# A change to a kernel

A Trainium2 kernel in raw Bass. Each change is traced through the code before it is run; then its result is given, and at the end why.

## The inputs

From the reference program:

~~~python
kernel_name = 'mk_hybrid_d2_jaxref_r8_728a81'
~~~

The reference program's inputs, by name, type and shape:

~~~text
L0_attn_a_x: float32 [2, 1024, 128]
L0_attn_a_W_qkv: float32 [128, 384]
L0_attn_a_b_qkv: float32 [384]
L0_attn_a_A_qkv: float32 [128, 8]
L0_attn_a_B_qkv: float32 [8, 384]
L0_attn_a_W_proj: float32 [128, 128]
L0_attn_a_b_proj: float32 [128]
L0_attn_a_A_proj: float32 [128, 8]
L0_attn_a_B_proj: float32 [8, 128]
L0_attn_b_w_attn: float32 [384, 128]
L0_attn_b_b_attn: float32 [384]
L0_attn_b_w_proj: float32 [128, 128]
L0_attn_b_b_proj: float32 [128]
L0_ffn_W_r: float32 [128, 128]
L0_ffn_W_k: float32 [128, 128]
L0_ffn_W_v: float32 [128, 128]
L0_ffn_mu_r: float32 [128]
L0_ffn_mu_k: float32 [128]
L1_attn_a_W_in: float32 [192, 128]
L1_attn_a_W_gate: float32 [192, 128]
L1_attn_a_conv_w: float32 [192, 1, 4]
L1_attn_a_conv_b: float32 [192]
L1_attn_a_W_out: float32 [128, 192]
L1_attn_a_rg_in_w: float32 [192, 192]
L1_attn_a_rg_in_b: float32 [192]
L1_attn_a_rg_gate_w: float32 [192, 192]
L1_attn_a_rg_gate_b: float32 [192]
L1_attn_a_forget_lambda: float32 [192]
L1_attn_a_mlp_gate_w: float32 [192, 128]
L1_attn_a_mlp_up_w: float32 [192, 128]
L1_attn_a_mlp_down_w: float32 [128, 192]
L1_attn_a_norm1_w: float32 [128]
L1_attn_a_norm2_w: float32 [128]
L1_attn_b_Wq: float32 [128, 128]
L1_attn_b_bq: float32 [128]
L1_attn_b_Wk: float32 [128, 128]
L1_attn_b_bk: float32 [128]
L1_attn_b_Wv: float32 [128, 128]
L1_attn_b_bv: float32 [128]
L1_attn_b_Wo: float32 [128, 128]
L1_attn_b_bo: float32 [128]
L1_ffn_Wqkv: float32 [6, 128, 3072]
L1_ffn_q_scale: float32 [6, 64]
L1_ffn_k_scale: float32 [6, 64]
L1_ffn_Wo: float32 [6, 1024, 128]
L1_ffn_ln_g: float32 [6, 128]
L1_ffn_ln_b: float32 [6, 128]
L1_ffn_W1: float32 [6, 128, 682]
L1_ffn_b1: float32 [6, 682]
L1_ffn_W2: float32 [6, 341, 128]
L1_ffn_b2: float32 [6, 128]
~~~

## The kernel

This version passes the check below. Parts that the changes do not touch are left out, as marked.

~~~python
from contextlib import ExitStack, contextmanager
import numpy as np
import concourse.bass as bass
from concourse import mybir
F32, F32R, BF16 = mybir.dt.float32, mybir.dt.float32r, mybir.dt.bfloat16
ACT = mybir.ActivationFunctionType
ALU = mybir.AluOpType
AX = mybir.AxisListType
B, N, C = 2, 1024, 128
TILES = B * N // 128
BT = N // 128
PAD = 32
XW = PAD + N + 32
# ... lines 14 to 16 left out
HEADS, HD = 16, 8
HGROUPS = B * HEADS // 4
PAIRS = 8
QC = 96
# ... lines 21 to 23 left out
INNER = 341
# ... lines 25 to 48 left out
    slot, first = i // 8 % 4, i % 32 == 0
# ... lines 50 to 63 left out
    scale = (base[None, :] ** power[:, None]).astype(np.float32)
    scale = np.concatenate([scale, scale], -1)
# ... lines 66 to 73 left out
def build(nc, I, out):
    ctx = ExitStack()
    def sb(name, shape, dt=F32):
# ... lines 77 to 83 left out
    def stage(*names):
        sems = [sem(n) for n in names]
        with nc.Block() as block:
            yield (block, *sems)
        numbers = sorted(s.num for s in sems)
        while numbers:
            n = next((n for n in range(1, len(numbers)) if numbers[n] != numbers[0] + n), len(numbers))
            nc.gpsimd.sem_clear(range(numbers[0], numbers[0] + n))
            numbers = numbers[n:]
        nc.all_engine_barrier()
    def linker(eng, s):
        count = [0]
# ... lines 96 to 101 left out
    PS = ctx.enter_context(nc.psum_tensor("PS", [128, 8, 512], F32))
# ... lines 103 to 105 left out
        at = size = 0
    arena = XT = wbuf = causal_kq = causal_qk = None
    def cut(n, at=None):
        if at is not None:
            Cut.at = at
        a = arena[:, Cut.at:Cut.at + n]
        Cut.at += n
        assert Cut.at <= Cut.size, Cut.at
        return a
    ident = sb("ident", [128, 128])
    ident_b = sb("ident_b", [128, 128], BF16)
    ones = sb("ones", [128, 128])
    consts = sb("consts", [128, 4])
    eps_ap, rms_eps, ln256 = (consts[:, n:n + 1] for n in range(3))
    stats = sb("stats", [128, TILES, 6])
# ... lines 121 to 127 stand in the diff
        Room.uses += 1
        with ExitStack() as room:
            wbuf = room.enter_context(nc.sbuf_tensor(f"wbuf_{Room.uses}", [128, 2080], F32))
# ... lines 131 to 220 left out
    def channel_mix():
        w_r, w_k, w_v = (wbuf[:, 128 * n:128 * n + 128] for n in range(3))
# ... lines 223 to 231 left out
        with stage("mixed", "made", "kmm", "kact", "kdone", "rmm", "vmm", "rdone", "vlink") as (
# ... lines 233 to 265 left out
            def _(pe):
# ... lines 267 to 279 left out
                for k in range(4):
# ... lines 281 to 283 left out
                    for t in range(4):
                        last = nc.tensor.matmul(PS[:, 4 + k % 2, 128 * t:128 * t + 128], ka[:, 512 * k + 128 * t:512 * k + 128 * t + 128],
                                                w_v, start=True, stop=True)
                    last.then_inc(vmm, 1)
    def full_attention(kind):
        with workspace(18000) as room:
            attend(kind, room)
    def attend(kind, room):
        causal = kind == "causal"
        lora = kind == "lora"
# ... lines 294 to 300 stand in the diff
        neg_max = [cut(8).bitcast(BF16) for _ in range(2)]
        rden = cut(16)
        nothing = cut(64).bitcast(BF16)
# ... lines 304 to 306 left out
        high = [rounded(f"high{m}", [128, 512]) for m in range(2)]
# ... lines 308 to 334 left out
        def first_query(hf, kt):
            return 128 * (kt - 4 * hf) if causal and kt >= 4 * hf else 0
        steps = [(hf, kt) for hf in range(2) for kt in range(8) if not causal or kt < 4 * hf + 4]
        STEPS = len(steps)
        ALL = HGROUPS * STEPS
# ... lines 340 to 351 left out
        def last_step(half):
            return half // 2 * STEPS + (second if half % 2 == 0 else STEPS) - 1
# ... lines 354 to 368 left out
        number = {name: n for n, name in enumerate(order)}
# ... lines 370 to 372 left out
        with stage("delta", "weights", "spread_made", "grouped", "b_spread", "biases", "full", "free4", "free5", "free7", "made_first", "made", "preset", "vb_ready",
# ... lines 374 to 377 left out
            def need(eng, s, value):
                if value > 0:
                    eng.wait_ge(s, value)
            def filled(eng, *name):
                n = number[name]
                eng.wait_ge(full, n + 1)
                return PS[:, RING[n % 3], :], free[n % 3]
            def taken(eng, *name):
                n = number[name]
                eng.wait_ge(free[n % 3], n // 3 + 1)
# ... lines 388 to 426 left out
            def _(pe):
# ... lines 428 to 455 left out
                def scores(u):
# ... lines 457 to 461 left out
                    masked, first_q = causal and kt >= 4 * hf, first_query(hf, kt)
                    q, k = operand["q"][i % 3], operand["k"][i % 3]
                    for h in range(2):
                        at = 32 * (2 * (u % 2) + h)
# ... lines 466 to 470 left out
                def mask_scores(u):
                    hf, kt = steps[u // 2 % STEPS]
                    if causal and kt >= 4 * hf:
                        first_q = first_query(hf, kt)
                        for h in range(2):
# ... lines 476 to 498 stand in the diff
                            piece(name[1], name[2])
                            continue
                        if name[0] == "rows":
# ... lines 502 to 522 left out
                for t in range(START, ALL + 3):
                    for slot, (g, couple) in enumerate(couples_at(t)):
# ... lines 525 to 530 left out
                        if couple:
                            mask_maximum(g, couple)
                        if 0 <= t < ALL:
# ... lines 534 to 540 stand in the diff
                def evacuate(g, f):
                    n, half = PIECES[f]
                    c = 4 * (n == "k") + g % 4
# ... lines 544 to 548 left out
                    bank, bank_free = filled(act, "piece", g, f)
# ... lines 550 to 552 left out
                def rows(half):
                    bank, bank_free = filled(act, "rows", half)
                    need(act, rows_in, 64 * (half - 1))
                    nc.scalar.copy(max_rows[half % 2][:, :], bank[0:16, 0:128]).then_inc(bank_free, 1)
                def out_half(half):
                    act.wait_ge(pv_done, last_step(half) + 1)
                    if half >= 2:
                        act.wait_ge(full, number["out", half - 2] + 1)
                    nc.scalar.copy(OT[half % 2], PS[:, 6, :]).then_inc(o_ev, 1)
# ... lines 562 to 570 stand in the diff
                for t in range(START, ALL + 3):
                    for half in range(2 * HGROUPS):
                        if last_step(half) + 2 == t:
# ... lines 574 to 677 left out
    def rg_lru():
# ... lines 679 to 684 left out
        at = [0]
# ... lines 686 to 703 left out
        for m, p, n, lo in PLACES:
# ... lines 705 to 723 left out
        number = {name: n for n, name in enumerate(order)}
# ... lines 725 to 728 left out
        with stage(*names) as (block, full, free0, free1, free2, free3, free4, free5, free6, free7, padded, alink, dlink, sp_y, sq1, rs1, h_ready,
# ... lines 730 to 732 left out
            def filled(eng, *name):
                n = number[name]
                eng.wait_ge(full, n + 1)
                return PS[:, n % 8, :], free[n % 8]
# ... lines 737 to 889 left out
            def _(dve):
# ... lines 891 to 960 left out
                for k in MAINS:
                    bank, _ = filled(dve, "y", k)
                    xs = x_tok[:, 4 * k:4 * k + 4, :].rearrange("p t c -> p (t c)")
                    nc.vector.tensor_tensor(xs, bank, xs, ALU.add)
    def window_layers():
        room = ExitStack()
# ... lines 967 to 976 stand in the diff
        kT = [own(f"kT{m}", [128, XW]) for m in range(2)]
        qT = [own(f"qT{m}", [128, QW]) for m in range(2)]
        kT_b = [own(f"kT_b{m}", [128, XW], BF16) for m in range(2)]
        qT_b = [own(f"qT_b{m}", [128, QW], BF16) for m in range(2)]
        V = [own(f"V{m}", [128, CHUNKS, 256]) for m in range(2)]
        oT = [own(f"oT{m}", [128, QW]) for m in range(2)]
        PT = [own(f"PT{m}", [128, 2, 3 * QC]) for m in range(2)]
        log_den = own("log_den", [128, 3 * QC])
# ... lines 985 to 995 stand in the diff
        R = own("R", [128, 2, QC], BF16)
        max_parts = [own(f"max_parts{g}", [128, 32], BF16) for g in range(2)]
        norms2 = [own(f"norms2_{m}", [128, 16]) for m in range(2)]
        inv_norm = [own(f"inv_norm{m}", [128, 16]) for m in range(2)]
# ... lines 1000 to 1006 stand in the diff
        GROUPS = (range(0, 5), range(5, 11))
        STEPS = ((0, (0, 1, 2)), (0, (3, 4)), (1, (5, 6, 7)), (1, (8, 9, 10)))
        def present(l, b, p):
# ... lines 1010 to 1014 left out
        def late_names(l, b, p, slot):
            a, bb, oo, yy, ff = present(l, b, p)
# ... lines 1017 to 1039 left out
        def fill(l, b, p, name):
            if isinstance(l, int):
                return IN_FIRST[b, p, name] if l == 0 else N0 + K * (DEPTH - 1) + IN_TAIL[b, p, name]
            return l * K + (N0 - K + IN_LAYER[b, p, name])
# ... lines 1044 to 1051 left out
        def need(eng, s, value):
            if not (isinstance(value, int) and value <= 0):
                eng.wait_ge(s, value)
# ... lines 1055 to 1063 left out
                position(DEPTH, 0, p)
        def item(l, b, p):
            return l * 16 + (8 * b + p)
# ... lines 1067 to 1084 stand in the diff
            def taken(eng, l, b, p, name):
                need(eng, free[bank_of(l, b, p, name)], before(l, b, p, name) + 1)
            def need_apart(eng, s, value):
                need(eng, s, value)
                if not isinstance(value, int):
                    eng.sem_inc(passed, 1)
            def taken_apart(eng, l, b, p, name):
                need_apart(eng, free[bank_of(l, b, p, name)], before(l, b, p, name) + 1)
# ... lines 1093 to 1101 stand in the diff
                        for dst, lo, at in ((scales, 0, 64 * n), (scales, 32, 64 * n + 32), (swapped, 32, 64 * n), (swapped, 0, 64 * n + 32)):
                            sp.dma_start(dst[:, at:at + 32], src[:, lo:lo + 32].broadcast_to([128, 32])).then_inc(scales_in, 16)
                def ff_weights(layer):
                    sp.dma_start(w1[:, :], I["L1_ffn_W1"][bass.ds(layer, 1), :, :].rearrange("o p n -> (o p) n")).then_inc(ff_in, 16)
                    for n, (lo, width) in enumerate(FF):
                        sp.dma_start(w2[0:width, n, :], I["L1_ffn_W2"][bass.ds(layer, 1), lo:lo + width, :].rearrange("o p n -> (o p) n")).then_inc(ff_in, 16)
                    sp.dma_start(ff_cols[:, :], I["ff_cols"][bass.ds(layer, 1), :, :].rearrange("o p n -> (o p) n")).then_inc(ff_in, 16)
# ... lines 1109 to 1115 stand in the diff
                        taken_apart(sp, l, b, 6, "Z1")
                        ff_weights(l)
                    if a and p % 2 == 1:
                        if yy:
                            need_apart(sp, full, fill(l, b, p, "Y1") + 1)
                        for m in range(2):
# ... lines 1122 to 1146 stand in the diff
                                v_weights(following, j - 2)
                qk_weights(0, 0)
                sp.dma_start(base_a[:, :, :], I["c_rot_a"].rearrange("p (t n) -> p t n", t=BT)).then_inc(bases_in, 16)
                sp.dma_start(base_b[:, :, :], I["c_rot_b"].rearrange("p (t n) -> p t n", t=BT)).then_inc(bases_in, 16)
                v_weights(0, 0)
# ... lines 1152 to 1160 stand in the diff
            @block.tensor
            def _(pe):
                def bank_for(l, b, p, name):
# ... lines 1164 to 1206 left out
                def values(r, s, pair):
                    chunks = STEPS[s][1]
                    need(pe, exp_done, r * 4 + (s + 1))
                    need(pe, o_done, r * 4 + s)
                    for i, c in enumerate(chunks):
                        for h in range(2):
                            at = 128 * (pair % 2) + 64 * h
                            nc.tensor.matmul(PS[64 * h:64 * h + 64, 6, QC * i:QC * i + QC], V[pair // 2 % 2][:, c, at:at + 64],
                                             PT[s % 2][:, h, QC * i:QC * i + QC], start=True, stop=True, tile_position=(0, 64 * h))
                    for h in range(2):
                        last = nc.tensor.matmul(PS[64 * h:64 * h + 64, 7, 0:QC * len(chunks)], ones[:, 0:64], PT[s % 2][:, h, 0:QC * len(chunks)],
                                                start=True, stop=True, tile_position=(0, 64 * h))
                    last.then_inc(pv_full, 1)
# ... lines 1220 to 1227 stand in the diff
                            else:
                                taken(pe, l, 0, 7, "X1")
# ... lines 1230 to 1238 stand in the diff
                    for g in range(2):
                        taken(pe, l, b, p, f"x{2 * g}")
                        taken(pe, l, b, p, f"x{2 * g + 1}")
                        last = nc.tensor.matmul(PS[96:128, 4, QC * g:QC * g + QC].rearrange("p (u n) -> p u n", u=2), max_parts[g][:, :],
                                                ident_b[:, :].rearrange("p (u n) -> p u n", u=2)[:, :, 0:48], start=True, stop=True,
                                                tile_position=(0, 96))
                    last.then_inc(max_turned, 1)
                def outputs(l, b, p, f):
# ... lines 1247 to 1254 left out
                    last.then_inc(full, 1)
                def late(l, b, p, slot):
                    it, phi = item(l, b, p), ff_index(l, b)
                    for name in late_names(l, b, p, slot):
                        kind, f = name[0], int(name[1])
                        if kind == "Y":
                            outputs(l, b, p, f)
# ... lines 1262 to 1273 stand in the diff
                            bank = bank_for(l, b, p, name)
                            lo = 0 if kind == "q" else 128
                            for j in range(4):
                                last = nc.tensor.transpose(bank[:, 128 * j:128 * j + 128], rot[:, 4 * f + j, lo:lo + 128], ident[:, :])
                            last.then_inc(full, 1)
                        elif kind == "N":
# ... lines 1280 to 1283 left out
                            last.then_inc(full, 1)
                        elif kind in "GA":
                            k, n = f // 3, f % 3
# ... lines 1287 to 1299 stand in the diff
                            else:
                                taken(pe, l, b, 6, "A5")
                            bank = bank_for(l, b, p, name)
                            for j in range(4):
                                lo = 512 * f + 128 * j
# ... lines 1305 to 1314 left out
                def position(l, b, p):
# ... lines 1316 to 1333 left out
                        scores(l, b, p, r, 0)
                    late(l, b, p, 1)
                    for s in range(3):
# ... lines 1337 to 1343 stand in the diff
                layers(pe, position, second_batch)
            @block.scalar
            def _(act):
                load_ln_exp()
                def bring_in(b):
                    tiles = slice(BT * b, BT * b + BT)
                    act.wait_ge(set_stat, 2 * BT * (b + 1))
                    nc.scalar.activation(rstd[:, tiles], moments[:, tiles, 1], ACT.Ln, bias=eps_ap).then_inc(set_lnv, 1)
                    act.wait_ge(set_lnv, b + 1)
# ... lines 1353 to 1362 stand in the diff
                    need(act, cross_done, item(l, b, p) * 4 + (2 * (i // 2) - 2))
                    bank, _ = filled(act, l, b, p, f"Q{i}")
                    nc.scalar.copy(raw[:, 2 * i:2 * i + 2, :].rearrange("p t n -> p (t n)"), bank).then_inc(raw_in, 1)
                def square(l, b, p, h):
                    it = item(l, b, p)
# ... lines 1368 to 1370 left out
                def inverse_norm(l, b, p, h):
                    it = item(l, b, p)
# ... lines 1373 to 1394 left out
                def late(l, b, p, slot):
# ... lines 1396 to 1401 left out
                    for name in late_names(l, b, p, slot):
                        kind, f = name[0], int(name[1])
# ... lines 1404 to 1407 left out
                        bank, bank_free = filled(act, l, b, p, name)
                        if kind == "V":
                            if isinstance(l, int) and l == 0 and (b, p, f) == (0, 0, 0):
                                act.wait_ge(consts_made, 4)
                            n = min(2, CHUNKS - 2 * f)
                            nc.scalar.copy(V[(p + 1) // 2 % 2][:, 2 * f:2 * f + n, :].rearrange("p c n -> p (c n)"), bank[:, 0:256 * n]).then_inc(bank_free, 1)
                        elif kind == "K":
                            nc.scalar.copy(kT[p % 2][:, PAD + 512 * f:PAD + 512 * f + 512], bank).then_inc(bank_free, 1)
# ... lines 1416 to 1423 stand in the diff
                            width = FF[n][1]
                            nc.scalar.activation(gated[n][0:width, 512 * k:512 * k + 512], bank[0:width, :], ACT.Gelu,
                                                 bias=ff_cols[0:width, 3 + n:4 + n]).then_inc(bank_free, 1)
# ... lines 1427 to 1435 stand in the diff
                    if a:
                        raw_copy(l, b, p, 0)
                        raw_copy(l, b, p, 1)
# ... lines 1439 to 1460 left out
                            inverse_norm(l, b, p, 1)
                        late(l, b, p, s + 2)
                bring_in(0)
# ... lines 1464 to 1479 stand in the diff
                    need(pool, add_done, it * 2 + (h - 1))
                    src = raw[:, 4 * h:4 * h + 4, :].rearrange("p t (w h d) -> p (t w) h d", w=2, h=2)
                    dst = cross[h][:, :].rearrange("p (c h d) -> p c h d", c=8, h=2)
                    tab = tab_b[:, 4 * h:4 * h + 4, :].rearrange("p t (w d) -> p (t w) d", d=64)
                    for o, other in ((0, 32), (32, 0)):
                        nc.gpsimd.tensor_tensor(dst[:, :, :, o:o + 32], src[:, :, :, other:other + 32],
                                                tab[:, :, o:o + 32].unsqueeze(2).broadcast_to([128, 8, 2, 32]), ALU.mult).then_inc(cross_done, 1)
                def cast(l, b, p, h):
                    taken_apart(pool, l, b, p, f"K{h}")
                    lo = PAD + 512 * h
                    nc.gpsimd.tensor_copy(kT_b[p % 2][:, lo:lo + 512], kT[p % 2][:, lo:lo + 512]).then_inc(cast_done, 1)
                    taken_apart(pool, l, b, p, f"q{h}")
                    lo = 512 * h
# ... lines 1493 to 1499 stand in the diff
                                                ALU.mult).then_inc(tab_b_made, 1)
                        need(pool, tab_b_made, l + 1)
# ... lines 1502 to 1539 stand in the diff
                        nc.gpsimd.memset(k[:, PAD + N:XW], 0.0).then_inc(zeroed, 1)
# ... lines 1541 to 1547 stand in the diff
                pool.wait_ge(loaded, 32)
                nc.gpsimd.tensor_copy(E[:, :, :].rearrange("p e n -> p (e n)"), st_E).then_inc(consts_made, 1)
                nc.gpsimd.tensor_copy(block_mask[:, :, :].rearrange("p c n -> p (c n)"), st_mask).then_inc(consts_made, 1)
                pool.wait_ge(bases_in, 32)
                layers(pool, position, lambda: None)
            @block.vector
            def _(dve):
                def maxima(l, b, p, g):
                    r, n = item(l, b, p) - 1, len(GROUPS[g])
                    found = max_parts[g][:, 0:12].rearrange("p (h c) -> p h c", h=2)[:, :, 0:n]
                    for h in range(2):
                        bank, bank_free = filled(dve, l, b, p, f"x{2 * g + h}")
# ... lines 1560 to 1579 left out
                def normalise(l, b, p, h):
                    it = item(l, b, p)
# ... lines 1582 to 1585 left out
                def quotients(r, s, par):
                    chunks = STEPS[s][1]
                    lo, n = QC * chunks[0], QC * len(chunks)
                    need(dve, den_done, r * 4 + (s + 1))
                    nc.vector.tensor_tensor(oT[par][:, lo:lo + n], PS[:, 6, 0:n], rec_den[s % 2][:, 0:n], ALU.mult).then_inc(o_done, 1)
                def add_to_x(l, b, p, name, tile):
                    bank, bank_free = filled(dve, l, b, p, name)
                    x = x_run[:, tile:tile + 4, :].rearrange("p t c -> p (t c)")
                    nc.vector.tensor_tensor(x, bank, x, ALU.add).then_inc(bank_free, 1)
# ... lines 1595 to 1603 stand in the diff
                            nc.vector.bn_aggr(moments[:, t, :], stats[:, t, :]).then_inc(stat, 1)
# ... lines 1605 to 1611 stand in the diff
                        if kind == "A":
                            k, n = f // 3, f % 3
                            width = FF[n][1]
                            bank, bank_free = filled(dve, l, b, p, name)
                            u = gated[n][0:width, 512 * k:512 * k + 512]
                            nc.vector.scalar_tensor_tensor(u, bank[0:width, :], ff_cols[0:width, n:n + 1], u, ALU.add, ALU.mult).then_inc(bank_free, 1)
                        elif kind == "Y":
                            add_to_x(l, b, p, name, BT * (b if p >= 2 else 1 - b) + 4 * f)
                        elif kind == "Z":
# ... lines 1621 to 1632 stand in the diff
                    if a and b == 0 and p == 0:
                        need(dve, scales_in, l * 128 + 128)
                        nc.vector.tensor_tensor(tab_a[:, :, :], base_a[:, :, :], scales[:, :].unsqueeze(1).broadcast_to([128, BT, 128]),
                                                ALU.mult).then_inc(tab_a_made, 1)
# ... lines 1637 to 1666 left out
                def bring_in(b):
                    for t in range(BT * b, BT * b + BT):
                        nc.vector.bn_stats(stats[:, t, :], x_tok[:, t, :]).then_inc(set_stat, 1)
                    for t in range(BT * b, BT * b + BT):
                        dve.wait_ge(set_stat, 2 * BT * b + t % BT + 1)
                        nc.vector.bn_aggr(moments[:, t, :], stats[:, t, :]).then_inc(set_stat, 1)
                    dve.wait_ge(set_rs, b + 1)
# ... lines 1674 to 1684 stand in the diff
                bring_in(0)
                dve.wait_ge(bases_in, 32)
                layers(dve, position, second_batch)
# ... lines 1688 to 1730 left out
        parts = a.reshape(*a.shape[:-1], -1, 4, HD)
# ... lines 1732 to 1743 left out
    for n, (lo, width) in enumerate(chunks):
# ... lines 1745 to 1756 left out
    I = {name: nc.dram_tensor("in_" + name, a.shape, mybir.dt.from_np(a.dtype), kind="ExternalInput").ap() for name, a in arrays.items()}
# ... lines 1758 to 1761 left out
~~~

## The check

Each version is built for the chip and then run in the instruction-level simulator with its race detector on. The run must end, and the outputs must be finite and agree with the reference within bounds. A version can fail by a data race, a semaphore race, a deadlock, NaN or inf, wrong values, a read of memory that it has not written, or a refusal by the build. The simulator fills memory that was never written with NaN and refuses most reads of bytes that still belong to an earlier tile. The race detector takes semaphore waits and drains, with what follows from them, as order. Queue order serves between TensorE's matmuls and transposes, except in the row-tile case below; on another engine it does not order a compute instruction's write after an earlier compute instruction's read, whatever the distance. It also counts as data races, when nothing orders them, two engines on one PSUM bank and 32-partition quadrant, reads included; two matmuls from different row tiles of one tiling mode into one bank and quadrant; and two Pool instructions in which different Q7 cores both read or both write the same 16 partitions, the cores being counted from each operand's start partition. A wait on an engine's compute instruction covers its earlier compute instructions. Most reads of SBUF or PSUM bytes last written under another tensor's name are refused, padding included.

## Change 1, to the kernel above

~~~diff
--- before.py
+++ after.py
@@ -121,7 +121,6 @@
     moments = sb("moments", [128, TILES, 2])
     rstd = sb("rstd", [128, TILES])
     x_run = sb("x_run", [128, TILES, C])
-    PRODUCTS = ((0, 0), (0, 1), (1, 0))
     @contextmanager
     def general_room():
         nonlocal XT, wbuf, causal_kq, causal_qk
@@ -294,7 +293,7 @@
         def rounded(name, shape):
             return room.enter_context(nc.sbuf_tensor(f"{name}_{Room.uses}", shape, F32R))
         VB = [cut(BT * 128, 0 if m == 0 else None).rearrange("p (t h d) -> p t h d", t=BT, h=4) for m in range(2)]
-        PT = [cut(2 * 512) for m in range(4)]
+        PT = [cut(2 * 512) for m in range(6)]
         OT = [cut(512) for m in range(2)]
         o_tok = cut(HGROUPS * BT * 32).rearrange("p (i t n) -> p i t n", i=HGROUPS, t=BT)
         maxima = cut(64).rearrange("p (h q k) -> p h q k", h=4, q=8)
@@ -476,23 +475,26 @@
                             last = nc.tensor.matmul(PS[:, 2 * (u % 2) + h, first_q:first_q + 128], ident_b[:, :], causal_kq[:, :], start=False, stop=True,
                                                     skip_group_check=True)
                         last.then_inc(st_full, 1)
-                def values(t):
+                def values(t, part):
                     i, (hf, kt) = t // STEPS, steps[t % STEPS]
-                    first_q = first_query(hf, kt)
-                    pe.wait_ge(exp_done, 2 * t + 2)
-                    if kt == 0:
-                        need(pe, o_ev, 2 * i + hf)
-                    if t % STEPS == 0:
-                        pe.wait_ge(vb_ready, i + 1)
+                    lo, hi = max(first_query(hf, kt), 256 * part), 256 * part + 256
+                    if part == 0:
+                        pe.wait_ge(exp_done, 2 * t + 2)
+                        if kt == 0:
+                            need(pe, o_ev, 2 * i + hf)
+                        if t % STEPS == 0:
+                            pe.wait_ge(vb_ready, i + 1)
                     if causal and kt > 0:
-                        for _ in range(2):
-                            nc.tensor.matmul(PS[:, 6, :].rearrange("p (a n) -> p a n", a=4), nothing, nothing.unsqueeze(1).broadcast_to([128, 4, 128]),
-                                             start=False, stop=False, skip_group_check=True)
-                    for hh in range(4):
-                        last = nc.tensor.matmul(PS[32 * hh:32 * hh + 32, 6, first_q:512], VB[i % 2][:, kt, hh, :],
-                                                PT[(2 * t + hh // 2) % 4][:, 512 * (hh % 2) + first_q:512 * (hh % 2) + 512],
-                                                start=kt == 0, stop=t == last_step(2 * i + hf), tile_position=(0, 32 * hh))
-                    last.then_inc(pv_done, 1)
+                        nc.tensor.matmul(PS[:, 6, :].rearrange("p (a n) -> p a n", a=4), nothing, nothing.unsqueeze(1).broadcast_to([128, 4, 128]),
+                                         start=False, stop=False, skip_group_check=True)
+                    if lo < hi:
+                        for hh in range(4):
+                            last = nc.tensor.matmul(PS[32 * hh:32 * hh + 32, 6, lo:hi], VB[i % 2][:, kt, hh, :],
+                                                    PT[(2 * t + hh // 2) % 6][:, 512 * (hh % 2) + lo:512 * (hh % 2) + hi],
+                                                    start=kt == 0 and part == 0, stop=t == last_step(2 * i + hf), tile_position=(0, 32 * hh),
+                                                    skip_group_check=True)
+                    if part == 1:
+                        last.then_inc(pv_done, 1)
                 def fills(t, slot):
                     for name in late(t, slot):
                         if name[0] == "piece":
@@ -534,7 +536,9 @@
                             mask_scores(2 * t + slot)
                         fills(t, slot)
                         if slot == 1 and 0 < t <= ALL:
-                            values(t - 1)
+                            values(t - 1, 0)
+                        if slot == 0 and 1 < t <= ALL + 1:
+                            values(t - 2, 1)
             @block.scalar
             def _(act):
                 load_ln_exp()
@@ -562,9 +566,9 @@
                 def exponentials(u):
                     t = u // 2
                     act.wait_ge(st_full, u + 1)
-                    need(act, pv_done, t - 1)
+                    need(act, pv_done, t - 2)
                     first_q = first_query(*steps[t % STEPS])
-                    nc.scalar.activation(PT[u % 4].rearrange("p (a n) -> p a n", a=2)[:, :, first_q:512], PS[:, 2 * (u % 2):2 * (u % 2) + 2, first_q:512],
+                    nc.scalar.activation(PT[u % 6].rearrange("p (a n) -> p a n", a=2)[:, :, first_q:512], PS[:, 2 * (u % 2):2 * (u % 2) + 2, first_q:512],
                                          ACT.Exp).then_inc(exp_done, 1)
                 for f in range(4):
                     evacuate(0, f)
@@ -967,10 +971,8 @@
         Room.uses += 1
         def own(name, shape, dt=F32):
             return room.enter_context(nc.sbuf_tensor(f"{name}_{Room.uses}", shape, dt))
-        x_parts = [[own(f"x_{name}{b}", [128, XW], F32R) for name in ("high", "low")] for b in range(B)]
-        w_qk, w_v, w_o = own("w_qk", [128, 256]), own("w_v", [128, 2, 128]), [own(f"w_o{m}", [128, C]) for m in range(2)]
-        wqk_parts = [own(f"w_qk_{name}", [128, 256], F32R) for name in ("high", "low")]
-        wv_parts = [own(f"w_v_{name}", [128, 256], F32R) for name in ("high", "low")]
+        x_turned = [own(f"x_turned{b}", [128, XW]) for b in range(B)]
+        w_qk, w_v, w_o = ([own(f"{name}{m}", shape) for m in range(2)] for name, shape in (("w_qk", [128, 256]), ("w_v", [128, 2, 128]), ("w_o", [128, C])))
         raw, rot = own("raw", [128, BT, 256]), own("rot", [128, BT, 256])
         cross = [own(f"cross{m}", [128, 1024]) for m in range(2)]
         squares = own("squares", [128, 1024])
@@ -985,11 +987,10 @@
         rec_den = [own(f"rec_den{m}", [128, 3 * QC]) for m in range(2)]
         base_a, base_b, tab_a, tab_b = (own(name, [128, BT, 128]) for name in ("base_a", "base_b", "tab_a", "tab_b"))
         scales, swapped = own("scales", [128, 128]), own("swapped", [128, 128])
-        xs = own("xs", [128, BT, C])
-        n_parts = [own(f"n_{name}", [128, N], F32R) for name in ("high", "low")]
+        xs, staged = own("xs", [128, 2, BT, C // 2]), own("staged", [128, BT, C // 2])
+        nT = own("nT", [128, N])
         gated = [own(f"gated{n}", [128, N]) for n in range(3)]
         w1, w2 = own("w1", [128, 2 * INNER]), own("w2", [128, 3, C])
-        w1_parts = [own(f"w1_{name}", [128, 2 * INNER], F32R) for name in ("high", "low")]
         ff_cols, b2_row = own("ff_cols", [128, 8]), own("b2_row", [128, C])
         E = own("E", [128, 14, 128], BF16)
         block_mask = own("block_mask", [128, 7, KB], BF16)
@@ -1000,7 +1001,6 @@
         floors = own("floors", [128, 2])
         st_E, st_mask = (V[m][:, :, :].rearrange("p c n -> p (c n)")[:, 0:n] for m, n in ((0, 14 * 128), (1, 7 * KB)))
         normed_tok = gated[0][:, :].rearrange("p (t c) -> p t c", t=BT)
-        nT = gated[1]
         def shifted_columns(part, f):
             lo = PAD + 512 * f
             return part[0:64, lo:lo + 512], part[64:128, lo + 1:lo + 513 - f]
@@ -1067,18 +1067,18 @@
         def ff_index(l, b):
             return l * 2 + (b - 1)
         FF = [(0, 128), (128, 128), (256, INNER - 256)]
-        with stage("full", "free0", "free1", "free2", "free3", "max_turned", "rows_made", "wqk_in", "wqk_split", "wv_in", "wv_split", "wo_in", "scales_in", "tab_a_made", "tab_b_made",
+        with stage("full", "free0", "free1", "free2", "free3", "max_turned", "rows_made", "wqk_in0", "wqk_in1", "wv_in0", "wv_in1", "wo_in", "scales_in", "tab_a_made", "tab_b_made",
                    "st_full", "exp_done", "pv_full", "ln_done", "den_done", "o_done",
                    "raw_in", "sq_done", "red_done", "bounded", "ln2_done", "rn_ready", "cross_done", "add_done", "rot_done", "cast_done",
-                   "ff_in", "w1_split", "xs_in", "b2_added", "stat", "lnv", "rs", "normed", "nl_done", "xh_in", "passed",
-                   "bases_in", "loaded", "zeroed", "consts_made", "set_stat", "set_lnv", "set_rs", "set_normed", "set_turned", "set_high", "set_low") as (
-                block, full, free0, free1, free2, free3, max_turned, rows_made, wqk_in, wqk_split, wv_in, wv_split, wo_in, scales_in, tab_a_made, tab_b_made,
+                   "ff_in", "staged_in", "xs_in", "b2_added", "stat", "lnv", "rs", "normed", "passed",
+                   "bases_in", "loaded", "zeroed", "consts_made", "set_stat", "set_lnv", "set_rs", "set_normed", "set_turned", "set_in") as (
+                block, full, free0, free1, free2, free3, max_turned, rows_made, wqk_in0, wqk_in1, wv_in0, wv_in1, wo_in, scales_in, tab_a_made, tab_b_made,
                 st_full, exp_done, pv_full, ln_done, den_done, o_done,
                 raw_in, sq_done, red_done, bounded, ln2_done, rn_ready, cross_done, add_done, rot_done, cast_done,
-                ff_in, w1_split, xs_in, b2_added, stat, lnv, rs, normed, nl_done, xh_in, passed,
-                bases_in, loaded, zeroed, consts_made, set_stat, set_lnv, set_rs, set_normed, set_turned, set_high, set_low):
-            free = (free0, free1, free2, free3)
-            X_ZEROED, ZEROED = 10, 26
+                ff_in, staged_in, xs_in, b2_added, stat, lnv, rs, normed, passed,
+                bases_in, loaded, zeroed, consts_made, set_stat, set_lnv, set_rs, set_normed, set_turned, set_in):
+            free, wqk_in, wv_in = (free0, free1, free2, free3), (wqk_in0, wqk_in1), (wv_in0, wv_in1)
+            X_ZEROED, ZEROED = 6, 22
             def filled(eng, l, b, p, name):
                 need(eng, full, fill(l, b, p, name) + 1)
                 return PS[:, bank_of(l, b, p, name), :], free[bank_of(l, b, p, name)]
@@ -1093,9 +1093,9 @@
             @block.sync
             def _(sp):
                 def qk_weights(layer, p):
-                    sp.dma_start(w_qk[:, :], I["w_pairs"][bass.ds(layer * PAIRS + p, 1), :, 0:256].rearrange("o p n -> (o p) n")).then_inc(wqk_in, 16)
+                    sp.dma_start(w_qk[p % 2][:, :], I["w_pairs"][bass.ds(layer * PAIRS + p, 1), :, 0:256].rearrange("o p n -> (o p) n")).then_inc(wqk_in[p % 2], 16)
                 def v_weights(layer, j):
-                    sp.dma_start(w_v[:, :, :], I["w_pairs"][bass.ds(layer * PAIRS + 2 * j, 2), :, 256:384].rearrange("o p n -> p o n")).then_inc(wv_in, 16)
+                    sp.dma_start(w_v[j % 2][:, :, :], I["w_pairs"][bass.ds(layer * PAIRS + 2 * j, 2), :, 256:384].rearrange("o p n -> p o n")).then_inc(wv_in[j % 2], 16)
                 def scale_rows(layer):
                     for n, name in enumerate(("L1_ffn_q_scale", "L1_ffn_k_scale")):
                         src = I[name][bass.ds(layer, 1), :]
@@ -1109,7 +1109,6 @@
                     sp.dma_start(b2_row[:, :], I["L1_ffn_b2"][bass.ds(layer, 1), :].broadcast_to([128, C])).then_inc(ff_in, 16)
                 def position(l, b, p):
                     a, bb, oo, yy, ff = present(l, b, p)
-                    it = item(l, b, p)
                     following = l if b == 0 or not a else (l + 1) % DEPTH if isinstance(l, int) else sp.snap((l + 1) % DEPTH)
                     if ff and p == 7 and b == 0:
                         taken_apart(sp, l, b, 6, "Z0")
@@ -1122,25 +1121,22 @@
                             src = I["w_out_pairs"][bass.ds(l * PAIRS + (p - 1 + m), 1), :, :]
                             sp.dma_start(w_o[m][:, :], src.rearrange("o p n -> (o p) n")).then_inc(wo_in, 16)
                     if ff and p == 1:
-                        taken_apart(sp, l, b, 1, "Y0")
-                        taken(sp, l, b, 1, "Y1")
-                        src = x_run[:, BT * (1 - b):BT * (1 - b) + BT, :]
-                        sp.dma_start(xs[:, :, 0:64], src[:, :, 0:64]).then_inc(xs_in, 16)
-                        sp.dma_start(xs[1:128, :, 64:128], src[0:127, :, 64:128]).then_inc(xs_in, 16)
-                        sp.dma_start(xs[0:1, 1:BT, 64:128], src[127:128, 0:BT - 1, 64:128]).then_inc(xs_in, 16)
+                        need(sp, staged_in, ff_index(l, b) * 2 + 2)
+                        sp.dma_start(xs[1:128, 1, :, :], staged[0:127, :, :]).then_inc(xs_in, 16)
+                        sp.dma_start(xs[0:1, 1, 1:BT, :], staged[127:128, 0:BT - 1, :]).then_inc(xs_in, 16)
                     if a:
                         if b == 1 and p == 1:
                             need(sp, tab_a_made, l + 1)
                             need(sp, tab_b_made, l + 1)
                             scale_rows(following)
-                        need_apart(sp, wqk_split, it * 2 + 4)
+                        need_apart(sp, full, fill(l, b, p, "Q3") + 1)
                         if p < 6:
                             qk_weights(l, p + 2)
                         else:
                             qk_weights(following, p - 6)
                         if p % 2 == 0:
                             j = p // 2
-                            need(sp, wv_split, ff_index(l, b) * 8 + (8 + 2 * j + 4))
+                            need(sp, full, fill(l, b, p, "V5") + 1)
                             if j < 2:
                                 v_weights(l, j + 2)
                             else:
@@ -1152,9 +1148,7 @@
                 scale_rows(0)
                 sp.dma_start(st_E, I["c_E"]).then_inc(loaded, 16)
                 sp.dma_start(st_mask, I["c_blocks"]).then_inc(loaded, 16)
-                sp.wait_ge(wqk_split, 2)
                 qk_weights(0, 1)
-                sp.wait_ge(wv_split, 2)
                 v_weights(0, 1)
                 ff_weights(0)
                 layers(sp, position, lambda: None)
@@ -1220,8 +1214,8 @@
                 def query_keys(l, b, p, i):
                     if i == 0:
                         if isinstance(l, int) and l == 0 and p == 0:
-                            pe.wait_ge(set_low, 4 * b + 4)
-                        need(pe, wqk_split, item(l, b, p) * 2 + 2)
+                            pe.wait_ge(set_in, 2 * b + 2)
+                        need(pe, wqk_in[p % 2], l * 128 + (64 * b + 16 * (p // 2) + 16))
                         if p == 0 and not isinstance(l, int):
                             if b == 0:
                                 taken(pe, l - 1, 1, 7, "X1")
@@ -1230,9 +1224,8 @@
                     bank = bank_for(l, b, p, f"Q{i}")
                     for j in range(2):
                         t = 2 * i + j
-                        for n, (m, w) in enumerate(PRODUCTS):
-                            last = nc.tensor.matmul(bank[:, 256 * j:256 * j + 256], x_parts[b][m][:, PAD + 128 * t:PAD + 128 * t + 128], wqk_parts[w][:, :],
-                                                    start=n == 0, stop=n == 2)
+                        last = nc.tensor.matmul(bank[:, 256 * j:256 * j + 256], x_turned[b][:, PAD + 128 * t:PAD + 128 * t + 128], w_qk[p % 2][:, :],
+                                                start=True, stop=True)
                     last.then_inc(full, 1)
                 def max_rows(l, b, p):
                     need(pe, exp_done, (item(l, b, p) - 1) * 4)
@@ -1262,12 +1255,11 @@
                         elif kind == "V":
                             j = (p + 1) // 2
                             if f == 0:
-                                need(pe, wv_split, phi * 8 + (8 + 2 * j + 2))
+                                need(pe, wv_in[j % 2], phi * 32 + (32 + 16 * (j // 2) + 16))
                             bank = bank_for(l, b, p, name)
                             for c in range(2 * f, min(2 * f + 2, CHUNKS)):
-                                for n, (m, w) in enumerate(PRODUCTS):
-                                    last = nc.tensor.matmul(bank[:, 256 * (c % 2):256 * (c % 2) + 256], x_parts[b][m][:, QC * c:QC * c + 128], wv_parts[w][:, :],
-                                                            start=n == 0, stop=n == 2)
+                                last = nc.tensor.matmul(bank[:, 256 * (c % 2):256 * (c % 2) + 256], x_turned[b][:, QC * c:QC * c + 128],
+                                                        w_v[j % 2][:, :, :].rearrange("p o n -> p (o n)"), start=True, stop=True)
                             last.then_inc(full, 1)
                         elif kind in "Kq":
                             need(pe, rot_done, it * 2 + (f + 1))
@@ -1287,13 +1279,10 @@
                             lo, width = FF[n]
                             at = INNER + lo if kind == "G" else lo
                             if kind == "G" and n == 0:
-                                need(pe, nl_done, phi * 2 + (k + 1))
-                                need(pe, w1_split, (l + b) * 2)
+                                taken(pe, l, b, 3, f"N{k}")
+                                need(pe, ff_in, (l + b) * 96)
                             bank = bank_for(l, b, p, name)
-                            for m, (w, x) in enumerate(PRODUCTS):
-                                last = nc.tensor.matmul(bank[0:width, :], w1_parts[w][:, at:at + width], n_parts[x][:, 512 * k:512 * k + 512],
-                                                        start=m == 0, stop=m == 2)
-                            last.then_inc(full, 1)
+                            nc.tensor.matmul(bank[0:width, :], w1[:, at:at + width], nT[:, 512 * k:512 * k + 512], start=True, stop=True).then_inc(full, 1)
                         elif kind == "Z":
                             if f == 0:
                                 taken(pe, l, b, 5, "A2")
@@ -1337,7 +1326,7 @@
                         if bb:
                             scores(l, b, p, r, s + 1)
                             if isinstance(l, int) and l == 0 and (b, p) == (0, 1) and s == 0:
-                                pe.wait_ge(set_low, 8)
+                                pe.wait_ge(set_in, 4)
                             values(r, s, (p + 7) % 8)
                         late(l, b, p, s + 2)
                 turn_in(0)
@@ -1353,10 +1342,10 @@
                     nc.scalar.activation(rstd[:, tiles], rstd[:, tiles], ACT.Exp, scale=-0.5).then_inc(set_rs, 1)
                     act.wait_ge(zeroed, ZEROED if b else X_ZEROED)
                     for k in range(2 * b, 2 * b + 2):
-                        own_token, next_token = shifted_columns(x_parts[b][0], k % 2)
+                        own_token, next_token = shifted_columns(x_turned[b], k % 2)
                         act.wait_ge(set_turned, k + 1)
                         nc.scalar.copy(own_token, PS[0:64, 4 + k, :])
-                        nc.scalar.copy(next_token, PS[64:128, 4 + k, 0:512 - k % 2]).then_inc(set_high, 1)
+                        nc.scalar.copy(next_token, PS[64:128, 4 + k, 0:512 - k % 2]).then_inc(set_in, 1)
                 def second_batch():
                     bring_in(1)
                 def raw_copy(l, b, p, i):
@@ -1416,8 +1405,7 @@
                         elif kind == "q":
                             nc.scalar.copy(qT[p % 2][:, 512 * f:512 * f + 512], bank).then_inc(bank_free, 1)
                         elif kind == "N":
-                            nc.scalar.activation(nT[:, 512 * f:512 * f + 512], bank, ACT.Identity, scale=ff_cols[:, 6:7], bias=ff_cols[:, 7:8])
-                            nc.scalar.activation(n_parts[0][:, 512 * f:512 * f + 512], bank, ACT.Identity, scale=ff_cols[:, 6:7],
+                            nc.scalar.activation(nT[:, 512 * f:512 * f + 512], bank, ACT.Identity, scale=ff_cols[:, 6:7],
                                                  bias=ff_cols[:, 7:8]).then_inc(bank_free, 1)
                         elif kind == "G":
                             k, n = f // 3, f % 3
@@ -1427,9 +1415,9 @@
                             if f == 5:
                                 load_ln_exp()
                         elif kind == "X":
-                            own_token, next_token = shifted_columns(x_parts[1 - b][0], f)
+                            own_token, next_token = shifted_columns(x_turned[1 - b], f)
                             nc.scalar.copy(own_token, bank[0:64, :])
-                            nc.scalar.copy(next_token, bank[64:128, 0:512 - f]).then_inc(xh_in, 1)
+                            nc.scalar.copy(next_token, bank[64:128, 0:512 - f]).then_inc(bank_free, 1)
                 def position(l, b, p):
                     a, bb, oo, yy, ff = present(l, b, p)
                     r = item(l, b, p) - 1
@@ -1464,16 +1452,6 @@
                 layers(act, position, second_batch)
             @block.gpsimd
             def _(pool):
-                def split(parts, w, loaded, count, done, number):
-                    need(pool, loaded, count)
-                    nc.gpsimd.tensor_tensor(parts[0][:, :].rearrange("p (i n) -> p i n", i=2), w.rearrange("p (i n) -> p i n", i=2),
-                                            ones[:, :].unsqueeze(1).broadcast_to([128, 2, 128]), ALU.mult).then_inc(done, 1)
-                    need(pool, done, number * 2 + 1)
-                    nc.gpsimd.tensor_tensor(parts[1][:, :], w, parts[0][:, :], ALU.subtract).then_inc(done, 1)
-                def split_qk(number):
-                    split(wqk_parts, w_qk[:, :], wqk_in, number * 16 + 16, wqk_split, number)
-                def split_v(number):
-                    split(wv_parts, w_v[:, :, :].rearrange("p o n -> p (o n)"), wv_in, number * 16 + 16, wv_split, number)
                 def cross_terms(l, b, p, h):
                     it = item(l, b, p)
                     need(pool, raw_in, it * 4 + (2 * h + 2))
@@ -1493,7 +1471,7 @@
                     nc.gpsimd.tensor_copy(qT_b[p % 2][:, lo:lo + 512], qT[p % 2][:, lo:lo + 512]).then_inc(cast_done, 1)
                 def position(l, b, p):
                     a, bb, oo, yy, ff = present(l, b, p)
-                    it, phi = item(l, b, p), ff_index(l, b)
+                    phi = ff_index(l, b)
                     if a and b == 0 and p == 0:
                         need(pool, scales_in, l * 128 + 128)
                         nc.gpsimd.tensor_tensor(tab_b[:, :, :], base_b[:, :, :], swapped[:, :].unsqueeze(1).broadcast_to([128, BT, 128]),
@@ -1502,38 +1480,25 @@
                     if a:
                         cross_terms(l, b, p, 0)
                         cross_terms(l, b, p, 1)
-                        need(pool, full, fill(l, b, p, "Q3") + 1)
-                        split_qk(it + 1)
+                    if ff and p == 1:
+                        taken_apart(pool, l, b, 1, "Y0")
+                        taken_apart(pool, l, b, 1, "Y1")
+                        src = x_run[:, BT * (1 - b):BT * (1 - b) + BT, :]
+                        nc.gpsimd.tensor_copy(xs[:, 0, :, :], src[:, :, 0:64]).then_inc(staged_in, 1)
+                        nc.gpsimd.tensor_copy(staged[:, :, :], src[:, :, 64:128]).then_inc(staged_in, 1)
                     if a:
                         cast(l, b, p, 0)
                         cast(l, b, p, 1)
-                    if ff and p == 3:
-                        for f in range(2):
-                            taken(pool, l, b, p, f"N{f}")
-                            nc.gpsimd.tensor_tensor(n_parts[1][:, 512 * f:512 * f + 512], nT[:, 512 * f:512 * f + 512], n_parts[0][:, 512 * f:512 * f + 512],
-                                                    ALU.subtract).then_inc(nl_done, 1)
-                    if a:
-                        if p % 2 == 0:
-                            need(pool, full, fill(l, b, p, "V5") + 1)
-                            split_v(phi * 4 + (4 + p // 2 + 1))
-                    if a and b == 1 and p == 0:
-                        need_apart(pool, ff_in, l * 96 + 96)
-                        nc.gpsimd.tensor_copy(w1_parts[0][:, :], w1[:, :]).then_inc(w1_split, 1)
-                        need(pool, w1_split, l * 2 + 1)
-                        nc.gpsimd.tensor_tensor(w1_parts[1][:, :], w1[:, :], w1_parts[0][:, :], ALU.subtract).then_inc(w1_split, 1)
                     if ff and p == 2:
                         need(pool, ff_in, (l + b) * 96)
-                        need(pool, xs_in, phi * 48 + 48)
+                        need(pool, staged_in, phi * 2 + 2)
                         x = x_run[:, BT * (1 - b):BT * (1 - b) + BT, :]
                         nc.gpsimd.tensor_tensor(x, x, b2_row[:, :].unsqueeze(1).broadcast_to([128, BT, C]), ALU.add).then_inc(b2_added, 1)
                 nc.gpsimd.memset(floors[:, 0:1], -1e-24).then_inc(zeroed, 1)
                 nc.gpsimd.memset(floors[:, 1:2], 65536e-24).then_inc(zeroed, 1)
                 for b in range(B):
-                    for part in x_parts[b]:
-                        nc.gpsimd.memset(part[:, 0:PAD + 1].bitcast(F32), 0.0).then_inc(zeroed, 1)
-                        nc.gpsimd.memset(part[:, PAD + N:XW].bitcast(F32), 0.0).then_inc(zeroed, 1)
-                split_qk(0)
-                split_v(0)
+                    nc.gpsimd.memset(x_turned[b][:, 0:PAD + 1], 0.0).then_inc(zeroed, 1)
+                    nc.gpsimd.memset(x_turned[b][:, PAD + N:XW], 0.0).then_inc(zeroed, 1)
                 for m in range(2):
                     for k in (kT[m], kT_b[m]):
                         nc.gpsimd.memset(k[:, 0:PAD], 0.0).then_inc(zeroed, 1)
@@ -1541,7 +1506,7 @@
                     for z in (qT[m][:, N:QW], qT_b[m][:, N:QW], max_parts[m][:, :]):
                         nc.gpsimd.memset(z, 0.0).then_inc(zeroed, 1)
                 nc.gpsimd.memset(R[:, :, :], 0.0).then_inc(zeroed, 1)
-                nc.gpsimd.memset(xs[0:1, 0, 64:128], 0.0).then_inc(zeroed, 1)
+                nc.gpsimd.memset(xs[0:1, 1, 0, :], 0.0).then_inc(zeroed, 1)
                 pool.wait_ge(zeroed, ZEROED)
                 for g in range(2):
                     nc.gpsimd.tensor_copy(R[0:QC, g, :], ident_b[0:QC, 0:QC]).then_inc(consts_made, 1)
@@ -1595,9 +1560,9 @@
                 def late(l, b, p, slot):
                     phi, ff = ff_index(l, b), present(l, b, p)[4]
                     if ff and p == 2 and slot == 2:
-                        need(dve, xs_in, phi * 48 + 48)
+                        need(dve, xs_in, phi * 32 + 32)
                         for t in range(BT):
-                            nc.vector.bn_stats(stats[:, t, :], xs[:, t, :]).then_inc(stat, 1)
+                            nc.vector.bn_stats(stats[:, t, :], xs[:, :, t, :]).then_inc(stat, 1)
                     if ff and p == 2 and slot == 3:
                         need_apart(dve, stat, phi * 16 + 8)
                         for t in range(BT):
@@ -1605,7 +1570,7 @@
                     if ff and p == 3 and slot in (1, 2):
                         need(dve, rs, phi + 1)
                         for t in range(4 * slot - 4, 4 * slot):
-                            nc.vector.tensor_scalar(normed_tok[:, t, :], xs[:, t, :], moments[:, t, 0:1], rstd[:, t:t + 1],
+                            nc.vector.tensor_scalar(normed_tok[:, t, :].rearrange("p (h e) -> p h e", h=2), xs[:, :, t, :], moments[:, t, 0:1], rstd[:, t:t + 1],
                                                     ALU.subtract, ALU.mult).then_inc(normed, 1)
                     for name in late_names(l, b, p, slot):
                         kind, f = name[0], int(name[1])
@@ -1621,12 +1586,6 @@
                             if f == 0:
                                 need(dve, b2_added, phi + 1)
                             add_to_x(l, b, p, name, BT * (1 - b) + 4 * f)
-                        elif kind == "X":
-                            need(dve, xh_in, phi * 2 + (f + 1))
-                            bank, bank_free = filled(dve, l, b, p, name)
-                            high, low = (shifted_columns(part, f) for part in x_parts[1 - b])
-                            nc.vector.tensor_tensor(low[0], bank[0:64, :], high[0], ALU.subtract)
-                            nc.vector.tensor_tensor(low[1], bank[64:128, 0:512 - f], high[1], ALU.subtract).then_inc(bank_free, 1)
                 def position(l, b, p):
                     a, bb, oo, yy, ff = present(l, b, p)
                     r = item(l, b, p) - 1
@@ -1674,11 +1633,6 @@
                     for t in range(BT * b, BT * b + BT):
                         nc.vector.tensor_scalar(x_run[:, t, :], x_tok[:, t, :], moments[:, t, 0:1], rstd[:, t:t + 1],
                                                 ALU.subtract, ALU.mult).then_inc(set_normed, 1)
-                    for k in range(2 * b, 2 * b + 2):
-                        high, low = (shifted_columns(part, k % 2) for part in x_parts[b])
-                        dve.wait_ge(set_high, k + 1)
-                        nc.vector.tensor_tensor(low[0], PS[0:64, 4 + k, :], high[0], ALU.subtract).then_inc(set_low, 1)
-                        nc.vector.tensor_tensor(low[1], PS[64:128, 4 + k, 0:512 - k % 2], high[1], ALU.subtract).then_inc(set_low, 1)
                 def second_batch():
                     bring_in(1)
                     dve.wait_ge(zeroed, ZEROED)
~~~

### Trace

1. The hunks in order.
 - `PRODUCTS` goes.
 - `attend`: `PT` grows from 4 to 6 cuts. `values(t, part)` splits bank 6 into column halves, and `pv_done` rises only after part 1. The calls become `values(t - 1, 0)` and `values(t - 2, 1)`. `exponentials` waits `pv_done` t-2 and indexes modulo 6.
 - Window layers, buffers: high/low pairs become `x_turned`, doubled `w_qk`/`w_v`, `nT`, `xs` as [128,2,8,64] and `staged`.
 - Semaphores: `wqk_in0/1`, `wv_in0/1`, `staged_in` and `set_in` come in; the split semaphores go. `X_ZEROED` becomes 6, `ZEROED` 22.
 - Sync, PE, ACT, Pool and DVE follow: no splits, Pool copies for the token shift, `bn_stats` on `xs[:, :, t, :]`.

2. Bank 6 accumulation. Could part 1 at kt=0 add onto old sums, having `start=False`? Issue order is part0(t-2) at (t-1, slot 1), part1(t-2) at (t, slot 0), part0(t-1) at (t, slot 1). At kt=0, `first_query` is 0 for hf=0 (128*0) and for hf=1 (kt < 4). So part 0 runs for all four hh with start, on columns 0:256. The Trainium skill's PSUM page says the first matmul's flag clears the bits of the whole 2 KiB bank on the quadrants written. Part 1 finds columns 256:512 clear and overwrites them. Matmuls complete in order. This closes.

3. Empty halves. Causal hf=0, kt=2: first_q=256, part 0 has lo=256, hi=256, so only the `nothing` matmul runs, adding zero onto bits all set at kt=0. kt=3: first_q=384, part 1 covers 384:512. `last` is read only in part 1, where lo is at most 384, so it is always bound. The four value matmuls differ in column tile and share row position 0, so the row-tile hazard does not arise.

4. `PT` reuse. Step t writes slots 2t%6 and (2t+1)%6, last read by step t-3. `pv_done` >= t-2 means steps 0..t-3 finished both parts. t=3: slot 0, wait 1, step 0 finished. For the last step, ALL-1, part 1 falls at t=ALL+1, inside `range(START, ALL + 3)`. The reads use columns from max(first_q, 256*part), which the activation wrote.

5. Does the delay of `pv_done` make a cycle? `exponentials` at t needs part 1 of t-3, issued by PE at iteration t-1. `out_half` at t=last_step+2 needs part 1 of last_step, issued by PE in slot 0 of that same t, after `fills(t, 0)`. A fill there that needed this half's `o_ev` would block. `late(t, slot)` and the order list are left out. The range reaching ALL+2, one iteration past the last `out_half`, is consistent with the out transposes coming later. The next half's part 0, which waits `o_ev`, is in slot 1, after the needed part 1. No cycle shows.

6. Arena. `PT` adds 2048 words inside 18000. Visible cuts are VB 2048, PT 6144, OT 1024, o_tok 2048 and about 160 more, near 11430. Other cuts are left out, so the total cannot be formed.

7. `w_qk` counts. Each parity gets 8 loads a layer, 128 counts. At l=0, b=0: p=0 waits 16 on parity 0, the initial load. p=2 waits 32, issued after Q3 of p=0. b=1, p=7 waits 64+48+16=128, the eighth load. A new load waits on Q3 of the reader, which itself waited for the previous load, so one DMA per semaphore is in flight and the WAR is covered.

8. `w_v` counts. PE waits (2l+b)*32 + 16*(j//2)+16. j=0 gives 16; j=2 gives 32; b=1, j=0 gives 48. Parity 0 loads come as j=0, 2, then `following` j=0. The load after V5 at p=2j refills `w_v[j % 2]`, whose reads end with V5. This agrees. The [128,2,128] view merges to 256 contiguous columns.

9. Unwaited loads at the stage's end: the last prefetches have no printed waiter. The old code too issued a load at item+2 beyond Pool's item+1 wait. So nothing decides here.

10. Zero counts. Floors 2 plus 2*2 for `x_turned` give 6. Then 2*(4+3)=14, R and `xs` give 22. Both constants agree. ACT waits 6 before writing `x_turned[0]`, so the memset of column PAD comes first.

11. `set_in` rises once per k: 2 for batch 0, 4 for both. PE waits `2 * b + 2`, and 4 before values uses banks 6 and 7. DVE no longer reads banks 4 to 7, so ACT's evacuation is the only reader there. It covers its earlier `own_token` copy.

12. X. ACT alone now releases the bank; PE's `taken(... "X1")` then follows the `x_turned` writes. ACT writes after `full` for X, behind PE's earlier reads. DVE's X branch is gone with its `xh_in` wait, and its other branches call `filled` themselves.

13. `nT`. PE's G at n=0 waits `taken` N{k}, released after ACT writes that half. The next item's write waits on later PE transposes, behind all G/A reads. `w1` is waited by `ff_in` (l+b)*96: loads total 1+3+1+1=6, or 96. Its reload waits Z0 and Z1, past G and A.

14. `xs` and `staged`. Pool waits Y0 and Y1, released by DVE after updating `x_run`, copies twice, and `staged_in` reaches 2phi+2. SP waits that, then moves two DMAs, so `xs_in` is 32 per item and DVE's phi*32+32 agrees. Is Pool's `xs[:, 0]` ordered to DVE? Yes, through SP's wait and the DMA. Partition 0, token 0 of half 1 is the Pool memset, earlier on Pool than the waited copies.

15. Overwrite next item: Pool's wait on DVE's Y release comes after DVE's earlier `xs` reads and its `xs_in` wait, so both the DMA's read of `staged` and DVE's reads are done. The b2 add waits `staged_in`, so `x_run` was copied first.

16. Does Pool's new wait stall casts into a cycle? Y of p=1 belongs to earlier items' output; `raw_copy` for p=1 waits `cross_done`, issued before Pool's wait. The casts feed scores of item p, which PE runs at p+1. No printed line makes Y1 depend on the p=1 casts.

17. `bn_stats` on [128,2,64], 128 elements with 6 outputs. Mean and variance do not depend on element order if all free elements are one group. The Trainium skill does not say how two free dimensions are treated. The `tensor_scalar` shapes, [128,2,64] on both sides, match.

18. Space and names. `x_turned` saves 8704 bytes, `nT` nets -4096, `w1_parts` -5456, weights -2048, `staged` +2048; the room shrinks. `it` in SP and Pool's `position` has no printed use left. fp32 matmuls replace three-part products, so accuracy does not fall.

19. No printed fault stands. The riskiest access is the `staged` overwrite, closed by `taken_apart(pool, l, b, 1, "Y0")` through DVE's `xs_in` wait. The residual doubts are `bn_stats` with two free dimensions, the arena total and the unseen fill order. The forecast is a pass.

Verdict before the run: it passes the check (chance of passing: 77 in 100).

### Result

The version passed the check. It also gave the right result on a Trainium2 chip.

## Why change 1 passed

A near version failed with a semaphore race:

~~~text
SemaphoreRace: PE (I-13662) waits for semaphore $170 wqk_in >= 16, which can be met by SP (I-13170) (incremented it to 16) and also by SP (I-13184) (incremented it to 32): on hardware the wait may pass after either.
~~~

From that version to this one:

~~~diff
--- before.py
+++ after.py
@@ -1068,15 +1068,15 @@
             return l * 2 + (b - 1)
         FF = [(0, 128), (128, 128), (256, INNER - 256)]
-        with stage("full", "free0", "free1", "free2", "free3", "max_turned", "rows_made", "wqk_in", "wv_in", "wo_in", "scales_in", "tab_a_made", "tab_b_made",
+        with stage("full", "free0", "free1", "free2", "free3", "max_turned", "rows_made", "wqk_in0", "wqk_in1", "wv_in0", "wv_in1", "wo_in", "scales_in", "tab_a_made", "tab_b_made",
                    "st_full", "exp_done", "pv_full", "ln_done", "den_done", "o_done",
                    "raw_in", "sq_done", "red_done", "bounded", "ln2_done", "rn_ready", "cross_done", "add_done", "rot_done", "cast_done",
                    "ff_in", "staged_in", "xs_in", "b2_added", "stat", "lnv", "rs", "normed", "passed",
                    "bases_in", "loaded", "zeroed", "consts_made", "set_stat", "set_lnv", "set_rs", "set_normed", "set_turned", "set_in") as (
-                block, full, free0, free1, free2, free3, max_turned, rows_made, wqk_in, wv_in, wo_in, scales_in, tab_a_made, tab_b_made,
+                block, full, free0, free1, free2, free3, max_turned, rows_made, wqk_in0, wqk_in1, wv_in0, wv_in1, wo_in, scales_in, tab_a_made, tab_b_made,
                 st_full, exp_done, pv_full, ln_done, den_done, o_done,
                 raw_in, sq_done, red_done, bounded, ln2_done, rn_ready, cross_done, add_done, rot_done, cast_done,
                 ff_in, staged_in, xs_in, b2_added, stat, lnv, rs, normed, passed,
                 bases_in, loaded, zeroed, consts_made, set_stat, set_lnv, set_rs, set_normed, set_turned, set_in):
-            free = (free0, free1, free2, free3)
+            free, wqk_in, wv_in = (free0, free1, free2, free3), (wqk_in0, wqk_in1), (wv_in0, wv_in1)
             X_ZEROED, ZEROED = 6, 22
             def filled(eng, l, b, p, name):
@@ -1094,7 +1094,7 @@
             def _(sp):
                 def qk_weights(layer, p):
-                    sp.dma_start(w_qk[p % 2][:, :], I["w_pairs"][bass.ds(layer * PAIRS + p, 1), :, 0:256].rearrange("o p n -> (o p) n")).then_inc(wqk_in, 16)
+                    sp.dma_start(w_qk[p % 2][:, :], I["w_pairs"][bass.ds(layer * PAIRS + p, 1), :, 0:256].rearrange("o p n -> (o p) n")).then_inc(wqk_in[p % 2], 16)
                 def v_weights(layer, j):
-                    sp.dma_start(w_v[j % 2][:, :, :], I["w_pairs"][bass.ds(layer * PAIRS + 2 * j, 2), :, 256:384].rearrange("o p n -> p o n")).then_inc(wv_in, 16)
+                    sp.dma_start(w_v[j % 2][:, :, :], I["w_pairs"][bass.ds(layer * PAIRS + 2 * j, 2), :, 256:384].rearrange("o p n -> p o n")).then_inc(wv_in[j % 2], 16)
                 def scale_rows(layer):
                     for n, name in enumerate(("L1_ffn_q_scale", "L1_ffn_k_scale")):
@@ -1216,5 +1216,5 @@
                         if isinstance(l, int) and l == 0 and p == 0:
                             pe.wait_ge(set_in, 2 * b + 2)
-                        need(pe, wqk_in, item(l, b, p) * 16 + 16)
+                        need(pe, wqk_in[p % 2], l * 128 + (64 * b + 16 * (p // 2) + 16))
                         if p == 0 and not isinstance(l, int):
                             if b == 0:
@@ -1256,5 +1256,5 @@
                             j = (p + 1) // 2
                             if f == 0:
-                                need(pe, wv_in, phi * 64 + (64 + 16 * j + 16))
+                                need(pe, wv_in[j % 2], phi * 32 + (32 + 16 * (j // 2) + 16))
                             bank = bank_for(l, b, p, name)
                             for c in range(2 * f, min(2 * f + 2, CHUNKS)):
~~~

The place where it could most easily have broken is the startup weight load. The change deletes `sp.wait_ge(wqk_split, 2)`, which in the earlier passing kernel held `qk_weights(0, 1)` back until the first load had landed and been split. Now `qk_weights(0, 0)` and `qk_weights(0, 1)` can both be in flight.

The near version gave both loads the one semaphore `wqk_in`. The message says PE's wait for 16 could be met by SP (I-13170) or by SP (I-13184). The two instructions are those startup loads: only `qk_weights` raises `wqk_in` in the printed code, and 16 and 32 are its first two counts. The Trainium skill's DMA page states the rule: a semaphore counts a DMA's engines, so two DMAs in flight on one semaphore can fill the count early. Page and message agree.

Here `.then_inc(wqk_in[p % 2], 16)` separates the parities, and PE waits `l * 128 + (64 * b + 16 * (p // 2) + 16)`. Within a parity, SP's `need_apart(sp, full, fill(l, b, p, "Q3") + 1)` precedes the next load, and Q3 follows PE's wait for the previous one. So one load per semaphore is in flight.

`wv_in` has the same shape: `v_weights(0, 0)` and `v_weights(0, 1)` lost their wait too, and now use separate semaphores. No message names that half; its fault in the near version is likely, not run on its own.

The trace in hindsight. The forecast was right. Step 7 decided it: it reached "one DMA per semaphore is in flight", and its counts 16, 32 and 128 recount correctly; step 8 did the same for `w_v`.

Step 11 is false in "DVE no longer reads banks 4 to 7": `quotients` still reads `PS[:, 6, 0:n]`. Only DVE's startup `low` reads there were removed; the verdict is unaffected.

The pass settles, for the check, step 17's `bn_stats` doubt, step 6's arena total, and the fill order behind steps 5 and 16, which rested on left-out lines.

To carry over. When a change double-buffers DMA-loaded weights and removes the wait between loads, count the loads that can be in flight on each semaphore, and check that each load which a PE wait does not count is ordered after that wait or after the loads it counts.
